# A change to a kernel

A Trainium2 kernel in raw Bass. Each change is traced through the code before it is run; then its result is given, and at the end why.

## The inputs

The reference program's inputs, by name, type and shape:

~~~text
L0_attn_x: bfloat16 [1, 2048, 256]
L0_attn_Wq: bfloat16 [256, 256]
L0_attn_bq: bfloat16 [256]
L0_attn_Wk: bfloat16 [256, 64]
L0_attn_bk: bfloat16 [64]
L0_attn_Wv: bfloat16 [256, 64]
L0_attn_bv: bfloat16 [64]
L0_attn_Wo: bfloat16 [256, 256]
L0_ffn_gate_w: float32 [8, 256]
L0_ffn_w_gate: float32 [8, 256, 176]
L0_ffn_w_up: float32 [8, 256, 176]
L0_ffn_w_down: float32 [8, 176, 256]
L0_ffn_sw_gate: float32 [256, 704]
L0_ffn_sw_up: float32 [256, 704]
L0_ffn_sw_down: float32 [704, 256]
L0_ffn_shared_gate_w: float32 [256, 1]
~~~

## The kernel

This version passes the check below. Parts that the changes do not touch are left out, as marked.

~~~python
from contextlib import ExitStack
import numpy as np
import concourse.bass as bass
from concourse import mybir
P = 128
T = 2048
HID = 256
HEADS, KV_HEADS, D = 16, 4, 16
GROUP = HEADS // KV_HEADS
E, TOP, I, IS = 8, 2, 176, 704
ROPE_BASE = 1000000.0
SCALE = float(D) ** -0.5
KT = HID // P
NT = T // P
BLK = 512
NB = T // BLK
TPB = BLK // P
HALF = 2
TURNS = KV_HEADS // HALF
ROW = 32
EPT = P // E
ET = I // EPT
ST = -(-IS // P)
FT = ET + ST
SUB = 256
CHUNKS = T // SUB
CPB = CHUNKS // TURNS
LOGITS = E + 1
NEG = -3.0e38
M_BANKS, E_BANKS, GU_BANKS = 2, 2, 2
P_RING = 8
# ... lines 32 to 39 stand in the diff
F32, F32R, BF16 = mybir.dt.float32, mybir.dt.float32r, mybir.dt.bfloat16
AX = mybir.AxisListType
BLOCKS = [(0, qb) for qb in range(NB)] + [(1, qb) for qb in reversed(range(NB))]
# ... lines 43 to 56 left out
        kind = step[0]
        if kind in ("score", "max"):
# ... lines 59 to 61 left out
        if kind in ("escore", "exp"):
# ... lines 63 to 74 left out
    tiles = [(c, t) for c in range(CPB) for t in range(FT)]
# ... lines 76 to 81 left out
        "gate_up": ("pe", [("gate_up", *s) for s in tiles]), "tanh": ("act", [("tanh", *s) for s in tiles]),
# ... lines 83 to 122 left out
        for kind, (engine, queue) in streams.items():
# ... lines 124 to 151 left out
        _, start, kind, engine, step, from_slot = best
# ... lines 153 to 173 left out
def build(nc, a, out):
    steps = plan_body()
    n_units = sum(s[0] == "score" for s in steps)
    n_blocks = len(BLOCKS)
    n_exps = sum(s[0] == "exp" for s in steps)
    n_values = n_exps // GROUP
    n_tiles = CPB * FT
    m_slots = n_units + 2 * n_blocks
    scr_q = nc.dram_tensor("scr_q", (HEADS * D // P, P, T), BF16, kind="Internal").ap()
# ... lines 183 to 189 stand in the diff
        def sem(name):
            return ctx.enter_context(nc.semaphore(name))
        ps_m = ctx.enter_context(nc.psum_tensor("ps_m", [P, M_BANKS, BLK], F32))
        ps_e = ctx.enter_context(nc.psum_tensor("ps_e", [P, E_BANKS, BLK], F32))
        ps_gu = ctx.enter_context(nc.psum_tensor("ps_gu", [P, GU_BANKS, 2, SUB], F32))
        ps_o = ctx.enter_context(nc.psum_tensor("ps_o", [P, BLK], F32))
        ps_d = ctx.enter_context(nc.psum_tensor("ps_d", [P, SUB // P, HID], F32))
        w_gu = [sb(f"w_gu{n}", [P, KT, 2, FT, P], F32R) for n in range(2)]
        w_dn = [sb(f"w_dn{n}", [P, FT, HID], F32R) for n in range(2)]
        q_st = sb("q_st", [P, HALF, T], BF16)
        k_z = sb("k_z", [P, HALF, GROUP, T], BF16)
        v_all = sb("v_all", [P, NT, KV_HEADS, ROW], BF16)
        v_st = sb("v_st", [P, HALF, NT, ROW], BF16)
        x_c = sb("x_c", [P, 2, KT, SUB], F32R)
        c_c = sb("c_c", [P, 2, 2, SUB], F32)
        qte = sb("qte", [P, QTE_RING, BLK], BF16)
        cmat = sb("cmat", [P, QTE_RING, TPB, P], BF16)
        mx = sb("mx", [P, TPB, GROUP, NB], F32)
        negc = sb("negc", [P, TPB, GROUP], F32)
        prob = sb("prob", [P, P_RING, BLK], BF16)
# ... lines 210 to 216 stand in the diff
        h_lo = sb("h_lo", [P, F_RING, SUB], F32R)
        ident = sb("ident", [P, P], BF16)
        ident_f = sb("ident_f", [P, P], F32)
        mask_m = sb("mask_m", [P, P], BF16)
        mask_e = sb("mask_e", [P, P], BF16)
        wo = sb("wo", [P, KT, HID], BF16)
        w_r = sb("w_r", [P, KT, 2, LOGITS], F32R)
        w_rf = sb("w_rf", [P, KT, LOGITS], F32)
# ... lines 225 to 268 stand in the diff
        s_var, s_std = sem("s_var"), sem("s_std")
        s_xn, s_xtp, s_xt = sem("s_xn"), sem("s_xtp"), sem("s_xt")
        s_xr, s_xsaved = sem("s_xr"), sem("s_xsaved")
        s_qk, s_qkev, s_rope = sem("s_qk"), sem("s_qkev"), sem("s_rope")
        s_qsaved = [sem(f"s_qsaved{n}") for n in range(3)]
# ... lines 274 to 283 stand in the diff
        pv_done = sem("pv_done")
        c_ready, qte_ready = sem("c_ready"), sem("qte_ready")
        mx_ok = sem("mx_ok")
        o_copied = sem("o_copied")
        rec_ok, div_ok = sem("rec_ok"), sem("div_ok")
        gu_full = sem("gu_full")
        t_ok, a_ok, ac_ok, h_ok = sem("t_ok"), sem("a_ok"), sem("ac_ok"), sem("h_ok")
        hi_ok, lo_ok = sem("hi_ok"), sem("lo_ok")
        dn_done = sem("dn_done")
        d_copied = sem("d_copied")
        sp_waited = sem("sp_waited")
# ... lines 295 to 317 stand in the diff
                src = scr_q[bass.ds(turn, 1), half * 64 + h * D:half * 64 + (h + 1) * D, :]
                sp.dma_start(q_st[ROW * h:ROW * h + D, half, :], src.rearrange("o p t -> (o p) t"))\
                    .then_inc(st_q[half], 16)
                src = scr_k[bass.ds(turn * HALF + half, 1), :, :]
                sp.dma_start(k_z[ROW * h:ROW * h + D, half, h, :], src.rearrange("o p t -> (o p) t"))\
                    .then_inc(st_q[half], 16)
            sp.dma_start(v_st[:, half, :, :],
# ... lines 325 to 335 stand in the diff
            sp.dma_start(ident[:, :], a["ident"]).then_inc(s_id, 16)
            sp.dma_start(w_tmp[:, 0:KT * 4 * P + KT * 3 * 64], a["wqkv"]).then_inc(s_wqk, 16)
            sp.dma_start(bias_q[:, :, :], a["bq"]).then_inc(s_wqk, 16)
            sp.dma_start(bias_k[:, :], a["bk"]).then_inc(s_wqk, 16)
            sp.dma_start(bias_v[:, :], a["bv"].partition_broadcast(P)).then_inc(s_wqk, 16)
            sp.dma_start(w_rf[:, :, :], a["wr"]).then_inc(s_wqk, 16)
            for b in range(1, NB):
                sp.dma_start(x_in[:, TPB * b:TPB * (b + 1), :],
                             x_tiles[:, TPB * b:TPB * (b + 1), :]).then_inc(s_x[b], 16)
            for b in range(2):
                sp.dma_start(cos_sin[:, :, b * BLK:(b + 1) * BLK],
# ... lines 347 to 354 stand in the diff
                    if n < 2:
                        sp.dma_start(scr_q[n, :, b * BLK:(b + 1) * BLK], qk_ev[:, n, 0, :]).then_inc(s_qsaved[n], 16)
                    else:
                        sp.dma_start(scr_k.rearrange("g d t -> (g d) t")[:, b * BLK:(b + 1) * BLK],
                                     qk_ev[0:64, n, 0, :]).then_inc(s_qsaved[n], 16)
                if b + 2 < NB:
                    sp.dma_start(cos_sin[:, :, (b % 2) * BLK:(b % 2 + 1) * BLK],
                                 a["tables"][:, :, (b + 2) * BLK:(b + 3) * BLK]).then_inc(s_tab[b % 2], 16)
                sp.wait_ge(s_xr, 2 * b + 2)
                for c in range(BLK // SUB):
                    sp.dma_start(scr_x[b * (BLK // SUB) + c], x_c[:, c, :, :].bitcast(F32))\
                        .then_inc(s_xsaved, 16)
            sp.wait_ge(s_zero, 3)
            for h in range(GROUP):
                sp.dma_start(k_z[ROW * h + NEG_ROW:ROW * h + NEG_ROW + 2, 0, h, :], a["ones"]).then_inc(s_ones, 16)
            sp.wait_ge(s_v, NB)
            for n in range(KINDS):
# ... lines 372 to 406 stand in the diff
                        sp.sem_inc(sp_waited, 1)
                        sp.dma_start(scr_y[bass.ds(this_chunk + c, 1)].rearrange("o p t c -> (o p) (t c)"),
# ... lines 409 to 446 stand in the diff
                n_w = n_l = 0
                for step in steps:
# ... lines 449 to 455 stand in the diff
                        n_w += 1
                    if step[0] == "low":
                        pool.wait_ge(hi_ok, turn * n_tiles + n_l + 1)
                        nc.gpsimd.tensor_tensor(h_lo[:, n_l % F_RING, :], h_sb[:, n_l % 2, :],
                                                h_hi[:, n_l % F_RING, :].bitcast(F32),
                                                ALU.subtract).then_inc(lo_ok, 1)
# ... lines 462 to 478 stand in the diff
                        bias = bias_k[:, rot:rot + 1] if n == 2 else bias_q[:, rot, n:n + 1]
                        m = (b * KINDS + n) * 2 + rot
                        act.wait_ge(s_qk, m + 1)
                        if b:
# ... lines 483 to 501 stand in the diff
            act.nop().then_inc(d_copied, 1)
            with act.Fori(0, TURNS) as turn:
                n_x = n_g = n_h = 0
                for step in steps:
# ... lines 506 to 524 left out
                    if step[0] == "high":
                        act.wait_ge(h_ok, turn * n_tiles + n_h + GU_BANKS + 1)
                        act.wait_ge(dn_done, turn * n_tiles + n_h + 1)
                        nc.scalar.copy(h_hi[:, n_h % F_RING, :], h_sb[:, n_h % 2, :]).then_inc(hi_ok, 1)
                        n_h += 1
                    if step[0] == "chunk_out":
                        c = step[1]
                        act.wait_ge(dn_done, turn * n_tiles + (c + 1) * FT + F_RING)
# ... lines 533 to 538 stand in the diff
                               ps_gu[:, n % GU_BANKS, :, :]).then_inc(ep_b, 1)
        @block.vector
        def _(dve):
            chain = [0]
            def link(ins):
# ... lines 544 to 571 stand in the diff
                nc.vector.tensor_copy(x_t[:, :, b * BLK:(b + 1) * BLK],
                                      ps_d[:, :, :].rearrange("p a b -> p (a b)").bitcast(BF16)
                                      .rearrange("p (k t) -> p k t", k=KT)).then_inc(s_xt, 1)
# ... lines 575 to 585 left out
            def values(b):
                dve.wait_ge(s_vp, b + 1)
                bias = bias_v[:, :].rearrange("p (g d) -> p g d", d=D)
                for i in range(TPB):
                    last = nc.vector.tensor_tensor(v_all[:, TPB * b + i, :, 0:D],
# ... lines 591 to 608 stand in the diff
            def per_token(ap):
                return ap.unsqueeze(2).broadcast_to([P, NT, E])
            link(nc.vector.tensor_copy(lg[:, :, :], logit_ps[:, :, 1, :]))
            link(nc.vector.tensor_tensor(lg[:, :, :], logit_ps[:, :, 0, :], lg[:, :, :], ALU.add))
            link(nc.vector.tensor_reduce(st16[:, 0, :], lg[:, :, 0:E], AX.X, ALU.max))
            nc.vector.tensor_tensor(pr[:, :, :], lg[:, :, 0:E], per_token(st16[:, 0, :]),
                                    ALU.subtract).then_inc(s_lg, 1)
            dve.wait_ge(s_pr, 2)
# ... lines 617 to 659 stand in the diff
            nc.vector.engine_nop().then_inc(lo_ok, 2)
            nc.vector.engine_nop().then_inc(y_free, 2)
            with dve.Fori(0, TURNS) as turn:
# ... lines 663 to 668 left out
                for step in steps:
# ... lines 670 to 695 left out
                    if step[0] == "divide":
# ... lines 697 to 702 left out
                        for t in range(TPB):
                            dst = o_all[:, TPB * qb + t, bass.ds(turn * P + half * 64, 64)]\
                                .rearrange("p (h d) -> p h d", h=GROUP)
                            ins = nc.vector.tensor_tensor(dst, bank[:, t, :, 0:D],
# ... lines 707 to 718 left out
                    if step[0] == "hidden":
                        dve.wait_ge(ac_ok, turn * n_tiles + n_h + 1)
                        dve.wait_ge(lo_ok, turn * n_tiles + n_h + 1)
# ... lines 722 to 734 stand in the diff
                dve.wait_ge(ep_b, n + 1)
# ... lines 736 to 743 stand in the diff
            def transposes(b):
                pe.wait_ge(s_xn, b + 1)
                bank = ps_d[:, :, :].rearrange("p a b -> p (a b)").bitcast(BF16)
                for k in range(KT):
                    for i in range(TPB):
                        last = pe.transpose(bank[:, k * BLK + i * P:k * BLK + (i + 1) * P],
                                            x_in[:, TPB * b + i, k * P:(k + 1) * P], ident[:, :])
                last.then_inc(s_xtp, 1)
# ... lines 752 to 762 stand in the diff
                    for k in range(KT):
                        last = pe.matmul(ps_o[:, i * 64:(i + 1) * 64], x_t[:, k, b * BLK + i * P:b * BLK + (i + 1) * P],
                                         wv[:, k, :], start=(k == 0), stop=(k == KT - 1))
                last.then_inc(s_vp, 1)
                for n in range(KINDS):
                    for rot in range(2):
# ... lines 769 to 771 left out
                        for k in range(KT):
                            w = wk[:, k, rot, :] if n == 2 else wq[:, k, rot, n, :]
# ... lines 774 to 779 stand in the diff
                    for k in range(KT):
                        last = pe.matmul(ps_e[:, 0, col:col + 2 * LOGITS], x_c[:, i // 2, k, (i % 2) * P:(i % 2 + 1) * P],
                                         w_r[:, k, :, :].rearrange("p s l -> p (s l)"),
# ... lines 783 to 797 stand in the diff
                n_m = n_x = n_v = n_g = n_n = 0
                for step in steps:
# ... lines 800 to 849 left out
                    if step[0] == "turn_out":
# ... lines 851 to 853 left out
                        for t in range(TPB):
                            mm = pe.transpose(ps_m[:, n_m % M_BANKS, t * P:(t + 1) * P], o_sb[:, t * P:(t + 1) * P],
                                              ident_f[:, :])
                        mm.then_inc(m_full, 1)
# ... lines 858 to 865 stand in the diff
                                for part in range(2):
                                    mm = pe.matmul(ps_gu[:, n_g % GU_BANKS, g, :], w_gu[part][:, k, g, t, :],
                                                   x_c[:, c % 2, k, :], start=(k == 0 and part == 0),
                                                   stop=(k == KT - 1 and part == 1))
                        mm.then_inc(gu_full, 1)
                        n_g += 1
                    if step[0] == "down":
# ... lines 873 to 876 left out
                        for m in range(SUB // P):
                            tokens = slice(m * P, (m + 1) * P)
                            for n, (hp, wp) in enumerate(((h_hi, 0), (h_hi, 1), (h_lo, 0))):
                                mm = pe.matmul(ps_d[:, m, :], hp[:, n_n % F_RING, tokens], w_dn[wp][:, t, :],
                                               start=(t == 0 and m == 0 and n == 0), stop=(t == FT - 1 and n == 2),
                                               skip_group_check=True)
                        mm.then_inc(dn_done, 1)
                        n_n += 1
# ... lines 885 to 891 stand in the diff
                        mm = pe.transpose(bank[:, k * BLK + t * P:k * BLK + (t + 1) * P],
# ... lines 893 to 904 stand in the diff
    def arr(name):
        return np.ascontiguousarray(np.asarray(inputs[name]))
# ... lines 907 to 912 left out
        return np.stack([w, rotated(w, n)], axis=-2)
# ... lines 914 to 917 left out
    wgu = np.zeros((HID, 2, FT * P), f32)
# ... lines 919 to 922 left out
    wdn = np.zeros((FT * P, HID), f32)
# ... lines 924 to 935 left out
    return {
# ... lines 937 to 945 left out
        "wdn": wdn.reshape(FT, P, HID).transpose(1, 0, 2),
        "tables": tables.astype(bf16),
        "ident": np.eye(P, dtype=np.float32).astype(bf16),
# ... lines 949 to 955 stand in the diff
    from concourse.bass_utils import run_bass_kernel_spmd
# ... lines 957 to 966 left out
~~~

## The check

Each version is built for the chip and then run in the instruction-level simulator with its race detector on. The run must end, and the outputs must be finite and agree with the reference within bounds. A version can fail by a data race, a semaphore race, a deadlock, NaN or inf, wrong values, a read of memory that it has not written, or a refusal by the build. The simulator fills memory that was never written with NaN and refuses most reads of bytes that still belong to an earlier tile. The race detector takes semaphore waits and drains, with what follows from them, as order. Queue order serves between TensorE's matmuls and transposes, except in the row-tile case below; on another engine it does not order a compute instruction's write after an earlier compute instruction's read, whatever the distance. It also counts as data races, when nothing orders them, two engines on one PSUM bank and 32-partition quadrant, reads included; two matmuls from different row tiles of one tiling mode into one bank and quadrant; and two Pool instructions in which different Q7 cores both read or both write the same 16 partitions, the cores being counted from each operand's start partition. A wait on an engine's compute instruction covers its earlier compute instructions. Most reads of SBUF or PSUM bytes last written under another tensor's name are refused, padding included.

## Change 1, to the kernel above

~~~diff
--- before.py
+++ after.py
@@ -32,8 +32,7 @@
 FFN_BIAS, SCORE_BIAS, SCORE_FIRST, FFN_LATE = 0.0, 40000.0, 8000.0, 0.0
 QTE_RING = 4
 F_RING = 3
-RAW = 544
-RAW_RING = 5
+PIECE = 1088
 NEG_ROW = D
 ALU = mybir.AluOpType
 ACT = mybir.ActivationFunctionType
@@ -183,7 +182,8 @@
     scr_k = nc.dram_tensor("scr_k", (KV_HEADS, D, T), BF16, kind="Internal").ap()
     scr_y = nc.dram_tensor("scr_y", (CHUNKS, P, SUB // P, HID), F32, kind="Internal").ap()
     scr_x = nc.dram_tensor("scr_x", (CHUNKS, P, KT, SUB), F32, kind="Internal").ap()
-    scr_c = nc.dram_tensor("scr_c", (CHUNKS, P, 2, SUB), F32, kind="Internal").ap()
+    scr_e = nc.dram_tensor("scr_e", (CHUNKS, SUB // P, P, P), F32, kind="Internal").ap()
+    scr_g = nc.dram_tensor("scr_g", (CHUNKS, SUB), F32, kind="Internal").ap()
     with ExitStack() as ctx:
         def sb(name, shape, dt):
             return ctx.enter_context(nc.sbuf_tensor(name, shape, dt))
@@ -210,7 +210,9 @@
         o_sb = sb("o_sb", [P, BLK], F32)
         o_rec = sb("o_rec", [P, TPB, GROUP], F32)
         o_all = sb("o_all", [P, NT, HID], BF16)
-        work = sb("work", [P, 6, 2, SUB], F32)
+        SPLITS = 3
+        room = sb("room", [P, SPLITS * PIECE], F32)
+        work = room[:, 0:12 * SUB].rearrange("p (n a b) -> p n a b", n=6, a=2)
         tanh, act_g, act_c, h_sb = (work[:, n, :, :] for n in range(4))
         y_buf = work[:, 4:6, :, :].rearrange("p n a b -> p n (a b)")
         h_hi = sb("h_hi", [P, F_RING, SUB], F32R)
@@ -225,44 +227,48 @@
         spare = k_z[:, 1, :, :].rearrange("p h t -> p (h t)")
         x_in = spare[:, 0:NT * HID].rearrange("p (n c) -> p n c", c=HID)
         x_t = spare[:, NT * HID:2 * NT * HID].rearrange("p (k t) -> p k t", k=KT)
-        raw = work[:, :, :, :].rearrange("p n a b -> p (n a b)")[:, 0:RAW_RING * RAW]\
-            .rearrange("p (n c) -> p n c", c=RAW)
+        places = [room[:, n * PIECE:(n + 1) * PIECE] for n in range(SPLITS)]
+        places += [k_z[:, 0, :, :].rearrange("p h t -> p (h t)").bitcast(F32)[:, n * PIECE:(n + 1) * PIECE]
+                   for n in range(SPLITS)]
         w_tmp = o_all[:, 0:8, :].rearrange("p a b -> p (a b)")
         wq = w_tmp[:, 0:KT * 2 * 2 * P].rearrange("p (k m i n) -> p k m i n", k=KT, m=2, i=2)
         wk = w_tmp[:, KT * 4 * P:KT * 4 * P + KT * 2 * 64].rearrange("p (k m n) -> p k m n", k=KT, m=2)
         wv = w_tmp[:, KT * 4 * P + KT * 2 * 64:KT * 4 * P + KT * 3 * 64].rearrange("p (k n) -> p k n", k=KT)
         cos_sin = o_all[:, 8:16, :].rearrange("p a b -> p (a b)").rearrange("p (c t) -> p c t", c=2)
         qk_ev = prob[:, 0:8, :].rearrange("p (r c) t -> p r c t", c=2)
-        c_stage = [c_c[:, n, :, :].rearrange("p a b -> p (a b)") for n in range(2)]
         bias_q = sb("bias_q", [P, 2, 2], BF16)
         bias_k = sb("bias_k", [64, 2], BF16)
         bias_v = sb("bias_v", [P, 64], BF16)
-        stats = sb("stats", [P, TPB, 6], F32)
-        mv = sb("mv", [P, TPB, 2], F32)
-        mean_b = sb("mean_b", [P, TPB], BF16)
-        mean_f = sb("mean_f", [P, TPB], F32)
-        var_b = sb("var_b", [P, TPB], BF16)
-        std_b = sb("std_b", [P, 2, TPB], BF16)
-        rstd = sb("rstd", [P, TPB], F32)
+        stats = sb("stats", [P, NT, 6], F32)
+        mv = sb("mv", [P, NT, 2], F32)
+        mean_b = sb("mean_b", [P, NT], BF16)
+        mean_f = sb("mean_f", [P, NT], F32)
+        var_b = sb("var_b", [P, NT], BF16)
+        std_b = sb("std_b", [P, NT], BF16)
+        rstd = sb("rstd", [P, NT], F32)
         lg = sb("lg", [P, NT, LOGITS], F32)
         pr = sb("pr", [P, NT, E], F32)
         st16 = sb("st16", [P, 3, NT], F32)
         gate = sb("gate", [P, 2, NT], F32)
-        rank_b = sb("rank_b", [P, E, E], F32)
-        ranks = prob[:, :, :].rearrange("p a t -> p (a t)").bitcast(F32)\
-            .rearrange("p (s n a b) -> p s n a b", s=2, n=NT, a=E)
-        spread = [qte[:, n:n + 2, :].rearrange("p a t -> p (a t)").bitcast(F32).rearrange("p (t c) -> p t c", c=P)
-                  for n in (0, 2)]
-        x_ep = k_z[:, 1, 0:2, :].rearrange("p a t -> p (a t)").rearrange("p (n c) -> p n c", c=HID)
-        y_ep = k_z[:, 0, :, :].rearrange("p a t -> p (a t)").bitcast(F32).rearrange("p (n c) -> p n c", c=HID)
-        o_t = q_st
+        order = sb("order", [P, E], F32)
+        taken, left, pick = (o_sb[:, n * P:(n + 1) * P].rearrange("p (n e) -> p n e", e=E) for n in range(3))
+        c_t = sb("c_t", [P, 2, P], F32)
+        x_ep = k_z[:, 0, 0:2, :].rearrange("p a t -> p (a t)").rearrange("p (n c) -> p n c", c=HID)
+        y_ep = [k_z[:, 0, 2 + n // 2, :].bitcast(F32)[:, n % 2 * 512:(n % 2 + 1) * 512] for n in range(4)]
+        y_ep += [work[:, n, :, :].rearrange("p a b -> p (a b)") for n in range(CHUNKS - 6)]
+        y_ep += [y_buf[:, n, :] for n in range(2)]
+        y_ep = [y.rearrange("p (n c) -> p n c", c=HID) for y in y_ep]
+        o_t = [qte[:, :, :].rearrange("p r t -> p (r t)"), cmat[:, :, :, :].rearrange("p r t c -> p (r t c)")]
+        turned = [ps_m[:, n, :].bitcast(BF16).rearrange("p (k t) -> p k t", k=KT) for n in range(2)]
         at_b = prob[:, :, :].rearrange("p a t -> p (a t)").rearrange("p (n c) -> p n c", c=HID)
         ps_banks = [ps_gu[:, n, :, :].rearrange("p a b -> p (a b)") for n in range(GU_BANKS)]
         ps_banks += [ps_m[:, n, :] for n in range(M_BANKS)]
+        n_gu = KT * 2 * FT * P // PIECE
+        n_pieces = n_gu + FT * HID // PIECE
         s_x = [sem(f"s_x{b}") for b in range(NB)]
         s_id, s_const = sem("s_id"), sem("s_const")
         s_wqk, s_tab = sem("s_wqk"), [sem(f"s_tab{n}") for n in range(2)]
-        s_raw = [sem(f"s_raw{n}") for n in range(RAW_RING)]
+        s_raw = [sem(f"s_raw{n}") for n in range(n_pieces)]
         s_zero = sem("s_zero")
         s_vone = sem("s_vone")
         s_dve = sem("s_dve")
@@ -274,10 +280,11 @@
         s_vp, s_v = sem("s_vp"), sem("s_v")
         s_rt, s_lgcopy, s_lg, s_pr, s_gate = sem("s_rt"), sem("s_lgcopy"), sem("s_lg"), sem("s_pr"), sem("s_gate")
         s_cx, s_ct, s_cc = sem("s_cx"), sem("s_ct"), sem("s_cc")
-        s_csaved = [sem(f"s_csaved{n}") for n in range(4)]
+        s_csaved = sem("s_csaved")
         s_hi, s_lo = sem("s_hi"), sem("s_lo")
         s_wr, s_ones = sem("s_wr"), sem("s_ones")
         st_q = [sem(f"st_q{n}") for n in range(HALF)]
+        st_x = [sem(f"st_x{n}") for n in range(2)]
         st_c = [sem(f"st_c{n}") for n in range(2)]
         m_full, m_free = sem("m_full"), sem("m_free")
         e_full, e_exp = sem("e_full"), sem("e_exp")
@@ -295,23 +302,25 @@
         y_saved, y_free = sem("y_saved"), sem("y_free")
         on_ok = sem("on_ok")
         ep_y = [sem(f"ep_y{n}") for n in range(NT // 2)]
-        ep_x, ep_tp, ep_t, ep_p = sem("ep_x"), sem("ep_tp"), sem("ep_t"), sem("ep_p")
+        ep_x, ep_tp, ep_p = sem("ep_x"), sem("ep_tp"), sem("ep_p")
+        ep_t = [sem(f"ep_t{n}") for n in range(NB)]
         ep_b, ep_r, ep_o, s_out = sem("ep_b"), sem("ep_r"), sem("ep_o"), sem("s_out")
         x_tiles = a["x"].rearrange("o (n p) h -> p (o n) h", p=P)
         out_tiles = out.rearrange("o (n p) h -> p (o n) h", p=P)
-        raw_src = [a["wgu"].rearrange("p k g t n -> p (k g t n)")[:, n * RAW:(n + 1) * RAW]
-                   for n in range(KT * 2 * FT * P // RAW)]
-        raw_src += [a["wdn"].rearrange("p t n -> p (t n)")[:, n * RAW:(n + 1) * RAW]
-                    for n in range(FT * HID // RAW)]
         gu_flat = [w[:, :, :, :, :].rearrange("p k g t n -> p (k g t n)") for w in w_gu]
         dn_flat = [w[:, :, :].rearrange("p t n -> p (t n)") for w in w_dn]
-        n_gu = KT * 2 * FT * P // RAW
-        def split_to(part, n):
+        flat_src = [a["wgu"].rearrange("p k g t n -> p (k g t n)"), a["wdn"].rearrange("p t n -> p (t n)")]
+        def piece(gate_up, down, n):
             if n < n_gu:
-                return gu_flat[part][:, n * RAW:(n + 1) * RAW]
-            return dn_flat[part][:, (n - n_gu) * RAW:(n - n_gu + 1) * RAW]
-        NRAW = len(raw_src)
+                return gate_up[:, n * PIECE:(n + 1) * PIECE]
+            return down[:, (n - n_gu) * PIECE:(n - n_gu + 1) * PIECE]
+        def raw(n):
+            return places[n] if n < 2 * SPLITS else places[n % SPLITS]
+        def part(which, n):
+            return piece(gu_flat[which], dn_flat[which], n)
         KINDS = 3
+        GROUPS = [slice(0, TPB), slice(TPB, NT)]
+        ROOT_AT = 1
         block = ctx.enter_context(nc.Block())
         def load_group(sp, half, turn):
             for h in range(GROUP):
@@ -325,11 +334,15 @@
                          v_all[:, :, bass.ds(turn * HALF + half, 1), :].rearrange("p n o c -> p n (o c)"))\
                 .then_inc(st_q[half], 16)
         ST_Q = 16 * (2 * GROUP + 1)
-        def load_chunk(sp, c, chunk):
+        def load_input(sp, c, chunk):
             sp.dma_start(x_c[:, c % 2, :, :].bitcast(F32), scr_x[bass.ds(chunk, 1)].rearrange("o p k t -> (o p) k t"))\
+                .then_inc(st_x[c % 2], 16)
+        def load_weights(sp, c, chunk):
+            sp.dma_start(c_c[:, c % 2, 0, :].rearrange("p (i t) -> p i t", t=P),
+                         scr_e[bass.ds(chunk, 1)].rearrange("o i p t -> p (o i) t")).then_inc(st_c[c % 2], 16)
+            sp.dma_start(c_c[:, c % 2, 1, :], scr_g[bass.ds(chunk, 1), :].broadcast_to([P, SUB]))\
                 .then_inc(st_c[c % 2], 16)
-            sp.dma_start(c_c[:, c % 2, :, :], scr_c[bass.ds(chunk, 1)].rearrange("o p k t -> (o p) k t"))\
-                .then_inc(st_c[c % 2], 16)
+        ST_C = 16 * 2
         @block.sync
         def _(sp):
             sp.dma_start(x_in[:, 0:TPB, :], x_tiles[:, 0:TPB, :]).then_inc(s_x[0], 16)
@@ -347,8 +360,10 @@
                              a["tables"][:, :, b * BLK:(b + 1) * BLK]).then_inc(s_tab[b], 16)
             for name, dst in (("ident_f", ident_f), ("mask_m", mask_m), ("mask_e", mask_e)):
                 sp.dma_start(dst[:, :], a[name]).then_inc(s_const, 16)
-            sp.dma_start(rank_b[:, :, :], a["rank"].partition_broadcast(P)).then_inc(s_const, 16)
+            sp.dma_start(order[:, :], a["order"].partition_broadcast(P)).then_inc(s_const, 16)
             sp.dma_start(wo[:, :, :], a["wo"].rearrange("(k p) n -> p k n", p=P)).then_inc(s_const, 16)
+            for n in range(2 * SPLITS):
+                sp.dma_start(raw(n), piece(*flat_src, n)).then_inc(s_raw[n], 16)
             for b in range(NB):
                 for n in range(KINDS):
                     sp.wait_ge(s_rope, KINDS * b + n + 1)
@@ -372,35 +387,36 @@
                 sp.wait_ge(s_qsaved[n], 16 * NB)
             sp.wait_ge(s_ones, 16 * GROUP)
             load_group(sp, 0, 0)
-            for n in range(2 * NB):
-                sp.wait_ge(s_cc, n + 1)
-                which, b = n % 2, n // 2
-                src = c_stage[n % 2].rearrange("p (c t) -> p c t", t=SUB)
-                for c in range(2):
-                    sp.dma_start(scr_c[2 * b + c, :, which, :], src[:, c, :]).then_inc(s_csaved[n % 4], 16)
-            for n in range(4):
-                sp.wait_ge(s_csaved[n], 16 * 4)
             sp.wait_ge(s_xsaved, 16 * CHUNKS)
+            sp.wait_ge(s_rt, NB)
             for c in range(2):
-                load_chunk(sp, c, c)
+                load_input(sp, c, c)
+            sp.wait_ge(s_cc, 2)
+            sp.dma_start(scr_e.rearrange("c i (e j) t -> (c i e) j t", e=E),
+                         c_t[:, 0, :].unsqueeze(1).broadcast_to([P, EPT, P])).then_inc(s_csaved, 16)
+            sp.dma_start(scr_g.rearrange("c (i t) -> (c i) t", t=P), c_t[0:NT, 1, :]).then_inc(s_csaved, 16)
+            sp.wait_ge(s_csaved, 32)
+            for c in range(2):
+                load_weights(sp, c, c)
             sp.wait_ge(s_zero, 4)
             for h in range(GROUP):
                 sp.dma_start(k_z[ROW * h + NEG_ROW:ROW * h + NEG_ROW + 2, 1, h, :], a["ones"]).then_inc(s_ones, 16)
             sp.wait_ge(s_ones, 16 * 2 * GROUP)
-            load_group(sp, 1, 0)
             with sp.Fori(0, TURNS) as turn:
                 other = sp.snap(1 - turn)
                 this_chunk = sp.snap(turn * CPB)
                 other_chunk = sp.snap(other * CPB)
+                sp.wait_ge(on_ok, turn * n_blocks + 1)
+                sp.sem_inc(sp_waited, 1)
+                load_group(sp, 1, turn)
                 for step in steps:
                     if step[0] == "weigh" and step[2] == FT - 1:
                         c = step[1]
                         sp.wait_ge(ac_ok, turn * n_tiles + (c + 1) * FT)
                         sp.sem_inc(sp_waited, 1)
-                        if c < CPB - 2:
-                            load_chunk(sp, c, this_chunk + c + 2)
-                        else:
-                            load_chunk(sp, c, other_chunk + (c + 2 - CPB))
+                        chunk = this_chunk + c + 2 if c < CPB - 2 else other_chunk + (c + 2 - CPB)
+                        load_input(sp, c, chunk)
+                        load_weights(sp, c, chunk)
                     if step[0] == "chunk_out":
                         c = step[1]
                         sp.wait_ge(d_copied, turn * CPB + c + 1 + 1)
@@ -409,38 +425,42 @@
                                      y_buf[:, c % 2, :]).then_inc(y_saved, 16)
                         sp.wait_ge(y_saved, turn * (16 * CPB) + 16 * (c + 1))
                         sp.sem_inc(y_free, 1)
-                    if step[0] == "divide" and step[1] % NB == NB - 1:
-                        sp.wait_ge(on_ok, turn * n_blocks + step[1] + 2)
+                    if step == ("divide", NB - 1):
+                        sp.wait_ge(on_ok, turn * n_blocks + NB + 1)
                         sp.sem_inc(sp_waited, 1)
-                        load_group(sp, step[1] // NB, other)
-            for n in range(HALF):
-                sp.wait_ge(st_q[n], ST_Q * (TURNS + 1))
-            for n in range(2):
-                sp.wait_ge(st_c[n], 32 * (CHUNKS // 2 + 1))
+                        load_group(sp, 0, other)
+            sp.wait_ge(st_q[0], ST_Q * (TURNS + 1))
             sp.dma_start(x_ep, x_tiles).then_inc(ep_x, 16)
-            for n in range(NT // 2):
-                sp.dma_start(y_ep[:, 2 * n:2 * n + 2, :], scr_y[n]).then_inc(ep_y[n], 16)
+            for n in range(CHUNKS - 2):
+                if n == 4:
+                    sp.wait_ge(h_ok, TURNS * n_tiles + GU_BANKS)
+                sp.dma_start(y_ep[n], scr_y[n]).then_inc(ep_y[n], 16)
             for n in range(NT // 2):
                 sp.wait_ge(ep_o, n + 1)
-                sp.dma_start(out_tiles[:, 2 * n:2 * n + 2, :], y_ep[:, 2 * n:2 * n + 2, :]).then_inc(s_out, 16)
+                sp.dma_start(out_tiles[:, 2 * n:2 * n + 2, :], y_ep[n]).then_inc(s_out, 16)
             sp.wait_ge(s_out, 16 * (NT // 2))
+            sp.wait_ge(st_q[1], ST_Q * TURNS)
+            for n in range(2):
+                sp.wait_ge(st_x[n], 16 * (CHUNKS // 2 + 1))
+                sp.wait_ge(st_c[n], ST_C * (CHUNKS // 2 + 1))
         @block.gpsimd
         def _(pool):
-            for n in range(RAW_RING):
-                pool.dma_start(raw[:, n, :], raw_src[n]).then_inc(s_raw[n], 16)
             nc.gpsimd.memset(v_all[:, :, :, :], 0.0).then_inc(s_vone, 1)
             pool.wait_ge(s_vone, 1)
             nc.gpsimd.memset(v_all[:, :, :, D:D + 1], 1.0).then_inc(s_vone, 1)
-            nc.gpsimd.memset(k_z[:, 0, :, :].rearrange("p h t -> p (h t)").bitcast(F32), 0.0).then_inc(s_zero, 1)
             nc.gpsimd.memset(q_st[:, :, :].rearrange("p h t -> p (h t)").bitcast(F32), 0.0).then_inc(s_zero, 1)
             nc.gpsimd.memset(cmat[:, :, :, :].rearrange("p n t c -> p (n t c)").bitcast(F32), 0.0).then_inc(s_zero, 1)
-            for n in range(NRAW):
+            for n in range(n_pieces):
                 pool.wait_ge(s_hi, n + 1)
-                nc.gpsimd.tensor_tensor(split_to(1, n), raw[:, n % RAW_RING, :],
-                                        split_to(0, n).bitcast(F32), ALU.subtract).then_inc(s_lo, 1)
-                if n + RAW_RING < NRAW:
-                    pool.wait_ge(s_lo, n + 1)
-                    pool.dma_start(raw[:, n % RAW_RING, :], raw_src[n + RAW_RING]).then_inc(s_raw[n % RAW_RING], 16)
+                nc.gpsimd.tensor_tensor(part(1, n), raw(n), part(0, n).bitcast(F32),
+                                        ALU.subtract).then_inc(s_lo, 1)
+                pool.wait_ge(s_lo, n + 1)
+                following = n + 2 * SPLITS if n < SPLITS else n + SPLITS
+                if n < SPLITS or 2 * SPLITS <= n < n_pieces - SPLITS:
+                    pool.dma_start(raw(n), piece(*flat_src, following)).then_inc(s_raw[following], 16)
+                if n == 2 * SPLITS - 1:
+                    nc.gpsimd.memset(k_z[:, 0, :, :].rearrange("p h t -> p (h t)").bitcast(F32), 0.0)\
+                        .then_inc(s_zero, 1)
             pool.wait_ge(s_rt, NB)
             nc.gpsimd.memset(k_z[:, 1, :, :].rearrange("p h t -> p (h t)").bitcast(F32), 0.0).then_inc(s_zero, 1)
             with pool.Fori(0, TURNS) as turn:
@@ -449,7 +469,7 @@
                     if step[0] == "weigh":
                         _, c, t = step
                         if t == 0:
-                            pool.wait_ge(st_c[c % 2], turn * (32 * CPB // 2) + 32 * (c // 2 + 1))
+                            pool.wait_ge(st_c[c % 2], turn * (ST_C * CPB // 2) + ST_C * (c // 2 + 1))
                         pool.wait_ge(a_ok, turn * n_tiles + n_w + 1)
                         nc.gpsimd.tensor_tensor(act_c[:, n_w % 2, :], act_g[:, n_w % 2, :],
                                                 c_c[:, c % 2, 0 if t < ET else 1, :], ALU.mult).then_inc(ac_ok, 1)
@@ -462,17 +482,15 @@
                         n_l += 1
         @block.scalar
         def _(act):
-            def root(b):
-                act.wait_ge(s_var, b + 1)
-                nc.scalar.activation(std_b[:, b % 2, :], var_b[:, :], ACT.Sqrt).then_inc(s_std, 1)
-            SPLITS = 4
+            def root(group):
+                tiles = GROUPS[group]
+                act.wait_ge(s_var, group + 1)
+                nc.scalar.activation(std_b[:, tiles], var_b[:, tiles], ACT.Sqrt).then_inc(s_std, 1)
             def split(n):
-                act.wait_ge(s_raw[n % RAW_RING], 16 * (n // RAW_RING + 1))
-                nc.scalar.copy(split_to(0, n), raw[:, n % RAW_RING, :]).then_inc(s_hi, 1)
+                act.wait_ge(s_raw[n], 16)
+                nc.scalar.copy(part(0, n), raw(n)).then_inc(s_hi, 1)
             root(0)
             for b in range(NB):
-                if b + 1 < NB:
-                    root(b + 1)
                 for n in range(KINDS):
                     rows = 64 if n == 2 else P
                     for rot in range(2):
@@ -483,19 +501,21 @@
                             act.wait_ge(s_qsaved[n], 16 * b)
                         act.activation(qk_ev[0:rows, n, rot, :], ps_banks[m % 4][0:rows, :],
                                        ACT.Identity, bias=bias).then_inc(s_qkev, 1)
-                act.wait_ge(s_xt, b + 1)
+                    if b == 0 and n == ROOT_AT:
+                        root(1)
                 if b:
                     act.wait_ge(s_xsaved, 32 * b)
                     act.wait_ge(s_rt, b)
                 for c in range(BLK // SUB):
                     lo = b * BLK + c * SUB
                     nc.scalar.copy(x_c[:, c, :, :], x_t[:, :, lo:lo + SUB]).then_inc(s_xr, 1)
-                for n in range(SPLITS * b, SPLITS * (b + 1)):
-                    split(n)
+                if b < NB - 1:
+                    for n in range(SPLITS * b, SPLITS * (b + 1)):
+                        split(n)
             act.wait_ge(s_lg, 1)
             nc.scalar.activation(pr[:, :, :], pr[:, :, :], ACT.Exp).then_inc(s_pr, 1)
             nc.scalar.activation(gate[:, 0, :], lg[:, :, E], ACT.Tanh, scale=0.5).then_inc(s_pr, 1)
-            for n in range(SPLITS * NB, NRAW):
+            for n in range(SPLITS * (NB - 1), n_pieces):
                 split(n)
             act.nop().then_inc(e_exp, E_BANKS)
             act.nop().then_inc(o_copied, QTE_RING)
@@ -533,6 +553,11 @@
                         act.wait_ge(y_free, turn * CPB + c + 1)
                         nc.scalar.copy(y_buf[:, c % 2, :],
                                        ps_d[:, :, :].rearrange("p a b -> p (a b)")).then_inc(d_copied, 1)
+            for n in range(1, NB, 2):
+                act.wait_ge(ep_tp, n + 1)
+                for k in range(KT):
+                    last = nc.scalar.copy(o_t[k][:, n * BLK:(n + 1) * BLK], turned[n % 2][:, k, :])
+                last.then_inc(ep_t[n], 1)
             for n in range(NT // 2):
                 act.wait_ge(ep_p, n + 1)
                 nc.scalar.copy(at_b[:, 2 * n:2 * n + 2, :],
@@ -544,28 +569,33 @@
                 chain[0] += 1
                 ins.then_inc(s_dve, 1)
                 dve.wait_ge(s_dve, chain[0])
+            def statistics(group):
+                tiles = GROUPS[group]
+                for n in range(tiles.start, tiles.stop):
+                    if n % TPB == 0:
+                        dve.wait_ge(s_x[n // TPB], 16)
+                    last = nc.vector.bn_stats(stats[:, n, :], x_in[:, n, :])
+                link(last)
+                for n in range(tiles.start, tiles.stop):
+                    last = nc.vector.bn_aggr(mv[:, n, :], stats[:, n, :])
+                link(last)
+                nc.vector.tensor_copy(mean_b[:, tiles], mv[:, tiles, 0])
+                link(nc.vector.tensor_copy(var_b[:, tiles], mv[:, tiles, 1]))
+                nc.vector.tensor_copy(mean_f[:, tiles], mean_b[:, tiles])
+                nc.vector.tensor_scalar(var_b[:, tiles], var_b[:, tiles], 1e-5, None, ALU.add).then_inc(s_var, 1)
+            def roots(group):
+                tiles = GROUPS[group]
+                dve.wait_ge(s_std, group + 1)
+                dve.wait_ge(s_var, group + 1)
+                link(nc.vector.reciprocal(rstd[:, tiles], std_b[:, tiles]))
             def norm(b):
-                dve.wait_ge(s_x[b], 16)
-                for i in range(TPB):
-                    last = nc.vector.bn_stats(stats[:, i, :], x_in[:, TPB * b + i, :])
+                tiles = range(TPB * b, TPB * (b + 1))
+                for n in tiles:
+                    last = nc.vector.tensor_scalar(x_in[:, n, :], x_in[:, n, :], mean_f[:, n:n + 1], None,
+                                                   ALU.subtract)
                 link(last)
-                for i in range(TPB):
-                    last = nc.vector.bn_aggr(mv[:, i, :], stats[:, i, :])
-                link(last)
-                nc.vector.tensor_copy(mean_b[:, :], mv[:, :, 0])
-                link(nc.vector.tensor_copy(var_b[:, :], mv[:, :, 1]))
-                nc.vector.tensor_copy(mean_f[:, :], mean_b[:, :])
-                nc.vector.tensor_scalar(var_b[:, :], var_b[:, :], 1e-5, None, ALU.add).then_inc(s_var, 1)
-                dve.wait_ge(s_std, b + 1)
-                dve.wait_ge(s_var, b + 1)
-                link(nc.vector.reciprocal(rstd[:, :], std_b[:, b % 2, :]))
-                for i in range(TPB):
-                    last = nc.vector.tensor_scalar(x_in[:, TPB * b + i, :], x_in[:, TPB * b + i, :],
-                                                   mean_f[:, i:i + 1], None, ALU.subtract)
-                link(last)
-                for i in range(TPB):
-                    last = nc.vector.tensor_scalar(x_in[:, TPB * b + i, :], x_in[:, TPB * b + i, :],
-                                                   rstd[:, i:i + 1], None, ALU.mult)
+                for n in tiles:
+                    last = nc.vector.tensor_scalar(x_in[:, n, :], x_in[:, n, :], rstd[:, n:n + 1], None, ALU.mult)
                 last.then_inc(s_xn, 1)
             def store_xt(b):
                 dve.wait_ge(s_xtp, b + 1)
@@ -591,18 +621,24 @@
                                                    ps_o[:, i * 64:(i + 1) * 64].rearrange("p (g d) -> p g d", d=D),
                                                    bias, ALU.add)
                 last.then_inc(s_v, 1)
+            statistics(0)
+            roots(0)
+            norm(0)
             dve.wait_ge(s_wqk, 80)
             link(nc.vector.tensor_copy(w_r[:, :, 0, :], w_rf[:, :, :]))
             nc.vector.tensor_tensor(w_r[:, :, 1, :], w_rf[:, :, :], w_r[:, :, 0, :].bitcast(F32),
                                     ALU.subtract).then_inc(s_wr, 1)
+            store_xt(0)
+            statistics(1)
+            roots(1)
             dve.wait_ge(s_vone, 2)
-            norm(0)
             for b in range(NB):
-                store_xt(b)
                 if b + 1 < NB:
                     norm(b + 1)
                 values(b)
                 rope(b)
+                if b + 1 < NB:
+                    store_xt(b + 1)
             dve.wait_ge(s_rt, NB)
             dve.wait_ge(s_const, 80)
             logit_ps = ps_e[:, 0, 0:NT * 2 * LOGITS].rearrange("p (n s l) -> p n s l", n=NT, s=2)
@@ -617,43 +653,33 @@
             link(nc.vector.tensor_reduce(st16[:, 0, :], pr[:, :, :], AX.X, ALU.add))
             link(nc.vector.reciprocal(st16[:, 1, :], st16[:, 0, :]))
             link(nc.vector.tensor_tensor(pr[:, :, :], pr[:, :, :], per_token(st16[:, 1, :]), ALU.mult))
-            this = pr[:, :, :].unsqueeze(3).broadcast_to([P, NT, E, E])
-            other = pr[:, :, :].unsqueeze(2).broadcast_to([P, NT, E, E])
-            first = rank_b[:, :, :].unsqueeze(1).broadcast_to([P, NT, E, E])
-            more, same = ranks[:, 0, :, :, :], ranks[:, 1, :, :, :]
-            for n in range(KINDS):
-                dve.wait_ge(s_qsaved[n], 16 * NB)
-            nc.vector.tensor_tensor(more, other, this, ALU.is_gt)
-            link(nc.vector.tensor_tensor(same, other, this, ALU.is_ge))
-            link(nc.vector.tensor_tensor(same, same, first, ALU.mult))
-            link(nc.vector.tensor_tensor(more, more, same, ALU.max))
-            link(nc.vector.tensor_reduce(lg[:, :, 0:E], more, AX.X, ALU.add))
-            link(nc.vector.tensor_scalar(lg[:, :, 0:E], lg[:, :, 0:E], float(TOP), None, ALU.is_lt))
-            link(nc.vector.tensor_tensor(pr[:, :, :], pr[:, :, :], lg[:, :, 0:E], ALU.mult))
+            def per_expert(ap):
+                return ap.unsqueeze(1).broadcast_to([P, NT, E])
+            source = pr
+            for n in range(TOP):
+                link(nc.vector.tensor_reduce(st16[:, 0, :], source[:, :, :], AX.X, ALU.max))
+                link(nc.vector.tensor_tensor(pick[:, :, :], source[:, :, :], per_token(st16[:, 0, :]), ALU.is_equal))
+                link(nc.vector.tensor_tensor(pick[:, :, :], pick[:, :, :], per_expert(order[:, :]), ALU.mult))
+                link(nc.vector.tensor_reduce(st16[:, 0, :], pick[:, :, :], AX.X, ALU.max))
+                if n == 0:
+                    link(nc.vector.tensor_tensor(taken[:, :, :], pick[:, :, :], per_token(st16[:, 0, :]),
+                                                 ALU.is_equal))
+                    link(nc.vector.scalar_tensor_tensor(out=left[:, :, :], in0=taken[:, :, :], scalar=-2.0,
+                                                        in1=pr[:, :, :], op0=ALU.mult, op1=ALU.add))
+                    source = left
+                else:
+                    link(nc.vector.tensor_tensor(pick[:, :, :], pick[:, :, :], per_token(st16[:, 0, :]),
+                                                 ALU.is_equal))
+                    link(nc.vector.tensor_tensor(taken[:, :, :], taken[:, :, :], pick[:, :, :], ALU.add))
+            link(nc.vector.tensor_tensor(pr[:, :, :], pr[:, :, :], taken[:, :, :], ALU.mult))
             link(nc.vector.tensor_reduce(st16[:, 0, :], pr[:, :, :], AX.X, ALU.add))
             link(nc.vector.reciprocal(st16[:, 1, :], st16[:, 0, :]))
             link(nc.vector.tensor_scalar(st16[:, 1, :], st16[:, 1, :], 0.5, None, ALU.mult))
-            link(nc.vector.tensor_tensor(pr[:, :, :], pr[:, :, :], per_token(st16[:, 1, :]), ALU.mult))
-            link(nc.vector.tensor_scalar(gate[:, 1, :], gate[:, 0, :], 1.0, 0.25, ALU.add, ALU.mult))
-            def spread_out(n):
-                which, b = n % 2, n // 2
-                tiles = slice(TPB * b, TPB * (b + 1))
-                if which == 0:
-                    nc.vector.tensor_copy(spread[n % 2].rearrange("p t (e j) -> p t e j", e=E),
-                                          pr[:, tiles, :].unsqueeze(3).broadcast_to([P, TPB, E, EPT])).then_inc(s_cx, 1)
-                else:
-                    nc.vector.tensor_copy(spread[n % 2], gate[:, 1, tiles].unsqueeze(2).broadcast_to([P, TPB, P]))\
-                        .then_inc(s_cx, 1)
-            spread_out(0)
-            for n in range(2 * NB):
-                if n + 1 < 2 * NB:
-                    if n >= 1:
-                        dve.wait_ge(s_ct, n)
-                    spread_out(n + 1)
-                dve.wait_ge(s_ct, n + 1)
-                if n >= 2:
-                    dve.wait_ge(s_csaved[(n - 2) % 4], 32 * ((n - 2) // 4 + 1))
-                nc.vector.tensor_copy(c_stage[n % 2], ps_m[:, n % 2, :]).then_inc(s_cc, 1)
+            nc.vector.tensor_tensor(pr[:, :, :], pr[:, :, :], per_token(st16[:, 1, :]), ALU.mult).then_inc(s_cx, 1)
+            nc.vector.tensor_scalar(gate[:, 1, :], gate[:, 0, :], 1.0, 0.25, ALU.add, ALU.mult).then_inc(s_cx, 1)
+            dve.wait_ge(s_ct, 1)
+            nc.vector.tensor_copy(c_t[:, 0, :], ps_d[:, 0, 0:P]).then_inc(s_cc, 1)
+            nc.vector.tensor_copy(c_t[0:NT, 1, :], ps_d[0:NT, 0, P:2 * P]).then_inc(s_cc, 1)
             nc.vector.engine_nop().then_inc(m_free, M_BANKS)
             nc.vector.engine_nop().then_inc(h_ok, GU_BANKS)
             nc.vector.engine_nop().then_inc(on_ok, 1)
@@ -722,13 +748,11 @@
                         nc.vector.tensor_tensor(h_sb[:, n_h % 2, :], ps_gu[:, n_h % GU_BANKS, 1, :],
                                                 act_c[:, n_h % 2, :], ALU.mult).then_inc(h_ok, 1)
                         n_h += 1
-            for n in range(HALF):
-                dve.wait_ge(st_q[n], ST_Q * (TURNS + 1))
-            for n in range(NB):
+            for n in range(0, NB, 2):
                 dve.wait_ge(ep_tp, n + 1)
-                nc.vector.tensor_copy(o_t[:, :, n * BLK:(n + 1) * BLK],
-                                      ps_m[:, n % 2, :].bitcast(BF16).rearrange("p (k t) -> p k t", k=KT))\
-                    .then_inc(ep_t, 1)
+                for k in range(KT):
+                    last = nc.vector.tensor_copy(o_t[k][:, n * BLK:(n + 1) * BLK], turned[n % 2][:, k, :])
+                last.then_inc(ep_t[n], 1)
             dve.wait_ge(ep_x, 16)
             for n in range(NT // 2):
                 tiles = slice(2 * n, 2 * n + 2)
@@ -736,8 +760,12 @@
                 nc.vector.tensor_tensor(at_b[:, tiles, :], at_b[:, tiles, :], x_ep[:, tiles, :],
                                         ALU.add).then_inc(ep_r, 1)
                 dve.wait_ge(ep_r, n + 1)
-                dve.wait_ge(ep_y[n], 16)
-                nc.vector.tensor_tensor(y_ep[:, tiles, :], y_ep[:, tiles, :], at_b[:, tiles, :],
+                if n < CHUNKS - 2:
+                    dve.wait_ge(ep_y[n], 16)
+                else:
+                    dve.wait_ge(y_free, TURNS * CPB + 2)
+                    dve.wait_ge(d_copied, TURNS * CPB + 1)
+                nc.vector.tensor_tensor(y_ep[n], y_ep[n], at_b[:, tiles, :],
                                         ALU.add).then_inc(ep_o, 1)
         @block.tensor
         def _(pe):
@@ -752,11 +780,8 @@
             pe.wait_ge(s_id, 16)
             transposes(0)
             pe.wait_ge(s_wqk, 80)
-            pe.wait_ge(s_wr, 1)
             for b in range(NB):
                 pe.wait_ge(s_xt, b + 1)
-                if b + 1 < NB:
-                    transposes(b + 1)
                 if b:
                     pe.wait_ge(s_v, b)
                 for i in range(TPB):
@@ -774,6 +799,10 @@
                             last = pe.matmul(ps_banks[m % 4][0:64 if n == 2 else P, :], w,
                                              x_t[:, k, b * BLK:(b + 1) * BLK], start=(k == 0), stop=(k == KT - 1))
                         last.then_inc(s_qk, 1)
+                if b + 1 < NB:
+                    transposes(b + 1)
+                if b == 0:
+                    pe.wait_ge(s_wr, 1)
                 pe.wait_ge(s_xr, 2 * b + 2)
                 for i in range(TPB):
                     col = (TPB * b + i) * 2 * LOGITS
@@ -783,15 +812,9 @@
                                          start=(k == 0), stop=(k == KT - 1))
                 last.then_inc(s_rt, 1)
             pe.wait_ge(s_const, 80)
-            for n in range(2 * NB):
-                pe.wait_ge(s_cx, n + 1)
-                if n >= 2:
-                    pe.wait_ge(s_cc, n - 1)
-                for t in range(TPB):
-                    last = pe.transpose(ps_m[:, n % 2, t * P:(t + 1) * P], spread[n % 2][:, t, :], ident_f[:, :])
-                last.then_inc(s_ct, 1)
-            pe.wait_ge(s_cc, 2 * NB)
-            pe.wait_ge(s_lo, NRAW)
+            pe.wait_ge(s_cx, 2)
+            pe.transpose(ps_d[:, 0, 0:P], pr[:, :, :].rearrange("p n e -> p (n e)"), ident_f[:, :])
+            pe.transpose(ps_d[0:NT, 0, P:2 * P], gate[:, 1, :], ident_f[:, :]).then_inc(s_ct, 1)
             pe.nop().then_inc(pv_done, P_RING // GROUP)
             pe.nop().then_inc(dn_done, F_RING)
             with pe.Fori(0, TURNS) as turn:
@@ -858,8 +881,10 @@
                         n_m += 1
                     if step[0] == "gate_up":
                         _, c, t = step
+                        if c == 0 and t == 0:
+                            pe.wait_ge(s_lo, n_pieces)
                         if t == 0:
-                            pe.wait_ge(st_c[c % 2], turn * (32 * CPB // 2) + 32 * (c // 2 + 1))
+                            pe.wait_ge(st_x[c % 2], turn * (16 * CPB // 2) + 16 * (c // 2 + 1))
                         pe.wait_ge(h_ok, turn * n_tiles + n_g + 1)
                         for g in range(2):
                             for k in range(KT):
@@ -885,7 +910,7 @@
             pe.wait_ge(m_free, TURNS * m_slots + M_BANKS)
             for n in range(NB):
                 if n >= 2:
-                    pe.wait_ge(ep_t, n - 1)
+                    pe.wait_ge(ep_t[n - 2], 1)
                 bank = ps_m[:, n % 2, :].bitcast(BF16)
                 for k in range(KT):
                     for t in range(TPB):
@@ -893,12 +918,12 @@
                                           o_all[:, TPB * n + t, k * P:(k + 1) * P], ident[:, :])
                 mm.then_inc(ep_tp, 1)
             for n in range(NT // 2):
-                pe.wait_ge(ep_t, n // 2 + 1)
+                pe.wait_ge(ep_t[n // 2], 1)
                 if n >= GU_BANKS:
                     pe.wait_ge(ep_b, n - GU_BANKS + 1)
                 for t in range(2):
                     for k in range(KT):
-                        mm = pe.matmul(ps_gu[:, n % GU_BANKS, t, :], o_t[:, k, (2 * n + t) * P:(2 * n + t + 1) * P],
+                        mm = pe.matmul(ps_gu[:, n % GU_BANKS, t, :], o_t[k][:, (2 * n + t) * P:(2 * n + t + 1) * P],
                                        wo[:, k, :], start=(k == 0), stop=(k == KT - 1))
                 mm.then_inc(ep_p, 1)
 def host_layout(inputs):
@@ -949,7 +974,7 @@
         "ident_f": np.eye(P, dtype=np.float32),
         "mask_m": above.astype(bf16),
         "mask_e": above.T.astype(bf16),
-        "rank": np.tril(np.ones((E, E), np.float32), -1),
+        "order": np.arange(E, 0, -1, dtype=np.float32),
     }
 def kernel(**inputs):
     import concourse.bacc as bacc
~~~

### Trace

1. The diff, in order.
- Constants: `RAW`, `RAW_RING` become `PIECE = 1088`. `scr_c` becomes `scr_e` and `scr_g`.
- `work` becomes a view of `room`. Raw pieces sit in six `places`, three in `room` and three in `k_z` half 0.
- Statistics tensors widen to NT. `order`, `c_t` are new. `taken/left/pick` lie in `o_sb`.
- `x_ep`, `y_ep` move to `k_z` half 0, `work`, `y_buf`. `o_t` moves to `qte`, `cmat`.
- Semaphores: `s_raw` per piece, one `s_csaved`, `st_x`, `ep_t` per block.
- SP: raw loads, split chunk loads, `load_group(sp, 1, turn)` at loop start, new epilogue.
- Pool: `k_z` half 0 memset moved into the piece loop.
- ACT: `root` per group, `s_xt` wait gone, splits rescheduled, odd `o_t` copies.
- DVE: statistics in two groups, new top-2, two copies into `c_t`, even `o_t` copies.
- PE: transposes and `s_wr` wait moved, two transposes into `ps_d`, `s_cc` wait gone, `s_lo` wait moved into `gate_up`.

2. Space in bytes per partition. `w_gu` 69632, `w_dn` 34816, `q_st` 8192, `k_z` 32768, `v_all`+`v_st` 6144, `x_c`+`c_c` 8192, `qte`+`cmat` 8192, `mx`+`negc` 320, `prob` 8192, `o_sb`+`o_rec` 2112, `o_all` 8192, `room` 13056, `h_hi`+`h_lo` 6144: 205952. Identities and masks 1280, `wo` 1024, `w_r`+`w_rf` 216, biases 140, statistics 736, `lg`, `pr`, `st16`, `gate` 1408, `order`+`c_t` 1056: 211812. The Trainium skill's SBUF page gives 224 KiB less 16 KiB of scratch, 212992. About 1180 remain; rounding small tensors to 32 takes under 200. It fits.

3. Pieces. FT = 11+6 = 17, so n_gu = 8704/1088 = 8, plus 4352/1088 = 4: 12 pieces. SP loads 0..5. Pool, after `s_lo >= n+1`, loads 6,7,8 at n = 0,1,2 and 9,10,11 at n = 6,7,8; `raw(6)` is `places[0]`. ACT splits 0..8 in b = 0..2, then 9..11. Each `s_raw[n]` gets one load. `places` 3..5 end at 13056 of 16384 bytes. The half 0 memset comes after n = 5, with `s_hi` and `s_lo` at 6, so every reader is done.

4. Does `s_zero >= 3` still mean the same? Now `q_st`, `cmat`, `k_z` half 0 give 1, 2, 3, and half 1 gives 4 after `s_rt >= 4`. SP waits for 3 before the ones, then 4 for half 1. Pool reaches half 1 only after ACT's splits 9..11, which follow `s_lg`; DVE needs nothing from that memset, so no cycle forms.

5. Could DVE, ACT and PE hang in the prologue? DVE: statistics(0), roots(0), norm(0), `w_r`, store_xt(0), statistics(1), roots(1). roots(1) needs `s_std` 2, from ACT after qk m = 0..3 of block 0. PE issues those after `s_xt >= 1`, already given, with four banks free. ACT then needs `s_var` 2, from DVE before its wait. PE goes on to transposes(1), which need norm(1). Progress holds. A middle trip: PE at b = 2 waits `s_xt` 3, given after rope(1), which needs block 1's evictions.

6. Is `x_t` ordered for ACT without `s_xt`? ACT has waited for `s_qk` 6(b+1), and PE issued those after `s_xt >= b+1`. Ordered. PE rewrites `ps_d` in transposes(b+1) after the same wait, so store_xt(b) has read it. The bf16 matmuls do not use `w_r`; the first router matmul follows `s_wr`. `mean_f` is covered by `s_var >= group+1`, and `rstd` by `link`.

7. Top-2. `order` is 8..1. The first pass marks the row maximum, multiplies by `order`, and keeps the largest, hence the lowest index; zeros never equal that maximum. `left` becomes pr - 2 there, below every other. The second pass picks the next and adds it. Ties go to the lower index, as the old `rank` mask did. Every dependence has `link`. The ACT or loop writers of `o_sb` follow attention work on PE, which has passed `s_cx >= 2`.

8. Weights through DRAM. The transpose of `pr` puts n*8+e on partitions; `scr_e` as `(c i e) j t` with n = 2c+i matches, and j repeats 16 times. Reading gives partition e*16+j, the old `spread` layout. `gate` gives 16 rows for `scr_g`. SP waits `s_cc` 2, then `s_csaved` 32, before reading. `s_const` still counts five loads, 80.

9. With PE's `s_cc` wait gone, can a down matmul overwrite `ps_d` while DVE copies it? A real `hidden` on DVE follows those copies in its queue. ACT's `high` waits `h_ok ... + GU_BANKS + 1`, which only a real `hidden` reaches. The waits of `down` are left out, but its operand `h_hi` comes from that ACT copy. For `ps_e` and `ps_o`, `s_cx >= 2` covers DVE's reads; `ps_m` and `ps_gu` wait for `m_free` and `h_ok`, from DVE's later `engine_nop`s.

10. With `s_lo` moved, who may touch `room` early? `tanh` needs `gu_full`, whose first matmul follows `s_lo >= 12`; the other users follow it. Weights are covered by the same wait.

11. Loop loads. `load_input` first runs after `s_xsaved` 128 and `s_rt` 4. PE waits `st_x` 16, 32, then 48, 64 per parity; Pool waits `st_c` 32, 64, 96, 128. Both loads of a pair are needed for the count, and the next pair is issued only after `ac_ok`. Final totals are 80 and 160, as SP expects.

12. `load_group(sp, 1, turn)`: turn 0 waits `on_ok` 1, the initial one; turn 1 waits 9, all eight divides of turn 0. Nothing in turn 0 needs SP's turn 1. Totals are two loads for half 1, three for half 0. The exact form of the divide step is left out.

13. Epilogue. `x_ep` fills heads 0 and 1 of half 0, `y_ep` 0..3 fill heads 2 and 3. SP has waited `st_q[0]` in full, and half 0's last divide before that load. `y_ep` 4, 5 overwrite `tanh` and `act_g` after `h_ok` 2*68+2, the last `hidden`. Chunks 6 and 7 stay in `y_buf` 0 and 1; DVE waits `y_free` 10 and `d_copied` 9, so the store has read them and the copy has landed.

14. `o_t`: DVE reads bank 0 (n = 0, 2), ACT bank 1 (n = 1, 3). PE rewrites a bank only after `ep_t[n-2]`. Token pair n needs block n//2, the semaphore waited for. `qte` and `cmat` hold 2048 bf16 each; their PE readers precede `ep_tp`.

15. Nothing certain to fail was found. The riskiest new access is the down matmul into `ps_d` against DVE's `c_t` copies, closed by `act.wait_ge(h_ok, turn * n_tiles + n_h + GU_BANKS + 1)`. Residual risk lies in the left-out waits and step form, and in the SBUF margin. The forecast is a pass.

Verdict before the run: it passes the check (chance of passing: 82 in 100).

### Result

The version passed the check.

## Why change 1 passed

A near version failed with a data race:

~~~text
RaceCondition: Single-core race (core 0)
WRITE(x_c) without proper synchronization with prior op READ(x_c) which is PE instruction #137, but this WRITE is only synchronized with PE instructions through #136. The current op is SDMA packets on HWDGE queue of SP (qSPDynamicHW) engines 0,1,2,3,4,5,6,7,8,9,10,11,12,13,14,15 (#64 on engine 0).
Prior Instruction I-6035 :  PE Matmult wait:S[s_xr]>=8 out=[dt.float32@ps_e_set+216:[[1024, 128], [1, 18]]] in=[dt.float32r@w_r_set:[[36, 128], [1, 18]], dt.float32r@x_c_set:[[1024, 128], [1, 128]]] start_tensor_calc=True stop_tensor_calc=False tile_size=(128, 128) tile_position=(0, 0) 
[cut]
~~~

From that version to this one (the hunks that bear on the fault; 11 others are left out):

~~~diff
--- before.py
+++ after.py
@@ -390,4 +389,5 @@
             load_group(sp, 0, 0)
             sp.wait_ge(s_xsaved, 16 * CHUNKS)
+            sp.wait_ge(s_rt, NB)
             for c in range(2):
                 load_input(sp, c, c)
~~~

The place most exposed is SP's first refill of `x_c`. The change splits `load_chunk` and moves `load_input` ahead of the `s_cc` wait, so the input loads lose the order that came through DVE. In the kernel before, `sp.wait_ge(s_cc, n + 1)` followed DVE's `dve.wait_ge(s_rt, NB)`, which covered PE's router reads of `x_c`. Here `sp.wait_ge(s_rt, NB)` stands directly before `load_input(sp, c, c)`. The last router matmul of each block increments `s_rt`, and a wait on it covers PE's earlier reads.

The near version had only `sp.wait_ge(s_xsaved, 16 * CHUNKS)`, which proves that SP's own stores have read `x_c`, not that PE has. Its message names that pair: an SP DMA WRITE of `x_c` against a PE matmul with `S[s_xr]>=8` and output at `ps_e_set+216`. Column 216 is 12 * 18, the first router tile of block 3. SP was ordered through PE #136 and the read is #137. The other 11 hunks between the two versions are left out, so what they change cannot be read here; the printed line alone is enough to order SP after that read. The deciding rule, from the code and the message: a store's completion does not order a write after another engine's read that the storing engine was not itself ordered after when it issued the store.

The trace in hindsight. Step 11 holds the deciding fact, "`load_input` first runs after `s_xsaved` 128 and `s_rt` 4", but does not say that `s_rt` protects PE's router reads. Step 15 ranked `ps_d` as riskiest instead. Recounted and right: 211812 bytes, 12 pieces, `s_const` 80, `st_x` 80, `st_c` 160, `h_ok` 138. Step 5's claim about `rope(1)` rests on a left-out body, and `s_xt` 3 also needs `s_xtp` 3 from `transposes(2)`. Steps 9, 10 and 12 rest on left-out lines: the waits of `down`, `tanh`'s wait and the `on_ok` increments. The pass settles space, and the simulator's view of prologue progress and these orders, nothing about a chip.

To carry over. When a load into a shared buffer is moved ahead of a wait, list every engine that still reads the old bytes and find a wait for each; a wait for the DMA that stored those bytes does not cover a matmul that reads them too, unless the engine that issued that DMA was already ordered after the matmul.
